# A change to a kernel

A Trainium2 kernel in Tile for eight cores. Each change is traced through the code before it is run; then its result is given, and at the end why.

## The inputs

From the reference program:

~~~python
kernel_name = 'mk_prb_d1_jaxref_r4_2d4126'
~~~

The reference program's inputs, by name, type and shape, before any split over the cores:

~~~text
L0_attn_x: bfloat16 [8, 512, 256]
L0_attn_W_q: bfloat16 [256, 256]
L0_attn_b_q: bfloat16 [256]
L0_attn_W_k: bfloat16 [256, 256]
L0_attn_b_k: bfloat16 [256]
L0_attn_W_v: bfloat16 [256, 256]
L0_attn_b_v: bfloat16 [256]
L0_attn_W_o: bfloat16 [256, 256]
L0_attn_b_o: bfloat16 [256]
L0_attn_rel_k_table: bfloat16 [5, 16]
L0_attn_rel_v_table: bfloat16 [5, 16]
L0_ffn_W_r: bfloat16 [256, 256]
L0_ffn_W_k: bfloat16 [256, 256]
L0_ffn_W_v: bfloat16 [256, 256]
L0_ffn_mu_r: bfloat16 [256]
L0_ffn_mu_k: bfloat16 [256]
~~~

## The kernel

This version passes the check below.

~~~python
import math
import ml_dtypes
import numpy as np
import concourse.replica_groups as rg
from concourse import bass, mybir
from concourse.libnrt import PhysicalAddress
ET = mybir.EngineType
AF = mybir.ActivationFunctionType
ALU = mybir.AluOpType
BF = mybir.dt.bfloat16
F32 = mybir.dt.float32
NCORES = 8
NJ = 4
LIMIT = 41472.0
ORDER = """
warm bn0 mab ag0 sq0 bn1 rc0 ag1 xn0 sq1 tbl bcol rc1 tr0 xn1 eT0 tr1 ebc bn3 K0 eT1 xb1 ag3 Q0 bn2 Q1 eK0 qA0
vb D0 ag2 V0 eQ1 qB0 qA1 K1 rs2 eV0 SC0 SC1 E0 eK1 rvd qB1 xb3 misc xn3 xn2 E1 wtv emisc qf0 SC2 R tr2 ewv M0
E2 gR SC3 pdA0 eT2 pdA1 E3 M1 Q2 ma0 xd AV0 dgA M3 eQ2 K2 peA AV1 xmr0 SC4 pem M2 SC5 qA2 E4 wtr eK2 V2 mm0
qB2 E5 wtk ewr SC6 xmr1 M4 md0 sk0 E6 SC7 ma1 rr00 nr0 eV2 rr01 E7 mm1 SC8 nm0 rr10 xmk0 E8 rr11 AV4 M5 M6 SC9
ewk AV5 pdB0 th0 AV2 pdB1 SC10 E9 sk1 xmk1 AV3 md1 dgB sQ1 th1 kk00 ma2 M8 peB SC11 M7 ma3 E10 kk01 nr1 kk10
sQ0 kk11 nm1 E11 mm2 gmm ek0 SC12 AV8 mm3 E12 AV11 gr1 AV6 ek1 AV10 gtr xb2 SC13 AV7 gr2 E13 SC14 M9 M12 kv1
E14 kv0 eF1 M13 xb0 SC15 eF0 ot1 pz1 E15 SC16 ifV AV9 eO1 ot0 md2 eO0 E16 SC17 nr2 pj1 nm2 pz0 pj0 yo1 E17 M16
SC18 yo0 ot2 pz2 AV13 eO2 E18 AV15 X1 SC19 M17 pj2 X0 E19 AV16 yo2 AV17 AV14 AV12 X2 md30 AV18 nr30 md31 AV19
nm30 nr31 ot30 pz3 nm31 eO30 ot31 pj30 eO31 pj31 yo3 X3
"""
NC_ = 128 + 8 + 2 + 2
def input_shard_spec():
    return {"L0_attn_x": (("core_a", "core_b", "hbm"), None, None)}
def _consts():
    c = np.zeros((128, NC_), np.float32)
    p = np.arange(128)
    c[p, p] = 1.0
    c[p, 128 + p // 16] = 1.0
    c[:, 136] = (p // 16) % 2 == 0
    c[:, 137] = (p // 16) % 2 == 1
    c[0, 138:140] = -1.0
    c[1, 138] = 1.0
    c[2, 139] = 1.0
    return c.astype(ml_dtypes.bfloat16)
def _mask():
    m = (np.arange(128) // 16) % 2 == 0
    return np.repeat(m[:, None], 512, axis=1).astype(ml_dtypes.bfloat16)
def _addr(arm, rank):
    base = arm.logical - arm.logical % NCORES
    return PhysicalAddress.from_phys(rg.logical_to_physical_core_id(base + rank, trn_type="TRN2"))
def kernel(tc, ins, outs):
    nc = tc.nc
    x, out = ins["L0_attn_x"], outs[0]
    W = {k: ins["L0_attn_W_" + k] for k in "qkvo"}
    B = {k: ins["L0_attn_b_" + k] for k in "qkvo"}
    FW = {k: ins["L0_ffn_W_" + k] for k in "rkv"}
    mu = {k: ins["L0_ffn_mu_" + k] for k in "rk"}
    rk, rv = ins["L0_attn_rel_k_table"], ins["L0_attn_rel_v_table"]
    cdram = nc.inline_tensor(_consts(), name="kconsts")
    mdram = nc.inline_tensor(_mask(), name="kmask")
    V, S, G, T = nc.vector, nc.scalar, nc.gpsimd, nc.tensor
    with (
        tc.sbuf_pool(name="sb", bufs=1) as sb,
        tc.psum_pool(name="pss", bufs=2) as pss,
        tc.psum_pool(name="pso", bufs=1) as pso,
        tc.psum_pool(name="psm", bufs=3) as psm,
        tc.manual_schedule(),
    ):
        def tl(shape, name, dt=BF):
            return sb.tile(shape, dt, name=name)
        def pm(shape, name, dt=F32):
            return psm.tile(shape, dt, name=name, tag="m")
        every = [tl([128, NCORES, 256], f"every{j}") for j in range(NJ)]
        Y = [tl([128, 256], f"y{j}") for j in range(NJ)]
        X = tl([128, 4, 256], "X")
        cst = tl([128, NC_], "cst")
        rows = tl([1, 2, 256], "rows")
        bvb, bob, rvb = tl([128, 256], "bvb"), tl([128, 256], "bob"), tl([128, 48], "rvb")
        rkrep = tl([5, 8, 16], "rkrep")
        w = {k: tl([128, 2, 256], "w" + k) for k in "qkvo"}
        fw = {k: tl([128, 2, 256], "fw" + k) for k in "rkv"}
        ident, b8, D = cst[:, 0:128], cst[:, 128:136], cst[0:5, 138:140]
        xv = x[0].rearrange("(j p) c -> p j c", p=128)
        def ld(e, t, src):
            e.dma_start(out=t, in_=src)
        def wsrc(a):
            return a[:, :].rearrange("(a p) d -> p a d", p=128)
        def row(e, i, src):
            ld(e, rows[:, i], src[:].unsqueeze(0))
        ones = tl([128, 512], "ones")
        bq = tl([128, 2, 128], "bq")
        V.memset(bq[:], 0.0)
        maskA = tl([128, 2, 256], "maskA")
        S.preload_act_table_set("sqrt_and_others")
        ld(nc.sync, X[:, 0], xv[:, 0])
        ld(nc.scalar, cst[:], cdram[:, :])
        ld(nc.sync, X[:, 1], xv[:, 1])
        ld(nc.sync, w["k"][:], wsrc(W["k"]))
        ld(nc.sync, w["q"][:], wsrc(W["q"]))
        ld(nc.sync, X[:, 2:4], xv[:, 2:4])
        ld(nc.scalar, maskA[:].rearrange("p a b -> p (a b)"), mdram[:, :])
        ld(G, bq[0:1].rearrange("p a b -> p (a b)"), B["q"][:].unsqueeze(0))
        ld(nc.sync, w["v"][:], wsrc(W["v"]))
        ld(nc.sync, bvb[:], B["v"][:].unsqueeze(0).to_broadcast([128, 256]))
        ld(nc.sync, rvb[:], rv[0:3, :].rearrange("r d -> (r d)").unsqueeze(0).to_broadcast([128, 48]))
        ld(nc.sync, bob[:], B["o"][:].unsqueeze(0).to_broadcast([128, 256]))
        ld(nc.sync, fw["r"][:], wsrc(FW["r"]))
        ld(nc.sync, fw["k"][:], wsrc(FW["k"]))
        row(nc.sync, 0, mu["r"])
        row(nc.sync, 1, mu["k"])
        ld(nc.sync, rkrep[:], rk[:, :].unsqueeze(1).to_broadcast([5, 8, 16]))
        ld(nc.sync, fw["v"][:], wsrc(FW["v"]))
        wov = W["o"][:, :].rearrange("(t g r) d -> t r g d", t=2, g=2)
        for t in range(2):
            ld(nc.sync, w["o"][64 * t : 64 * t + 64], wov[t])
        with tc.collective(
            replica_groups=[list(range(NCORES))], shared_outs=[e[:] for e in every], sems=NJ
        ) as cc:
            xnT = tl([128, 2, 514], "xnT")
            KT = tl([128, 2, 514], "KT")
            QAB = tl([128, 2, 2, 512], "QAB")
            VV = tl([128, 4, 2, 16, 17], "VV")
            eps = tl([128, 1], "eps", F32)
            vb = tl([128, 16, 16], "vb")
            nhalf = tl([128, 2], "nhalf", F32)
            okm = tl([128, 2, 128], "okm", mybir.dt.uint16)
            rvd = tl([128, 2, 17], "rvd")
            OT = tl([128, 4, 2, 128], "OT")
            warm = tl([128, 512], "warm")
            V.memset(warm[:], 0.0)
            V.memset(ones[:], 1.0)
            V.memset(eps[:], 1e-5)
            G.memset(nhalf[:], -0.5)
            G.memset(xnT[:, :, 0:2], 0.0)
            G.memset(KT[:, :, 0:2], 0.0)
            G.memset(VV[:, :, 1, :, 16:17], 1.0)
            G.memset(VV[0:1, 0, 0], 0.0)
            G.memset(rvd[:, :, 16:17], 0.0)
            G.memset(okm[:], 1)
            G.memset(OT[:], 0.0)
            def warmup(n):
                ps = pss.tile([128, 2, 512], F32, name="pswarm", tag="s")
                for i in range(n):
                    T.matmul(ps[:, i % 2], lhsT=warm[:, 0:128], rhs=warm[:], start=True, stop=True, skip_group_check=True)
            st = tl([128, 4, 6], "st", F32)
            mv = tl([128, 4, 2], "mv", F32)
            ve = tl([128, 4], "ve", F32)
            rstd = tl([128, 4], "rstd", F32)
            nmr = tl([128, 4], "nmr", F32)
            xn = tl([128, 4, 256], "xn")
            def stats(j):
                V.bn_stats(st[:, j], X[:, j])
                V.bn_aggr(mv[:, j], st[:, j])
            def rs(j0, n):
                s = slice(j0, j0 + n)
                G.tensor_scalar(ve[:, s], mv[:, s, 1], 1e-5, None, ALU.add)
                G.tensor_tensor(rstd[:, s], ve[:, s], nhalf[:, 0:n], ALU.pow)
            def rs_act(j):
                S.activation(ve[:, j : j + 1], mv[:, j, 1:2], AF.Sqrt, bias=eps[:])
            def xnorm(j):
                V.tensor_scalar(xn[:, j], X[:, j], mv[:, j, 0:1], rstd[:, j : j + 1], ALU.subtract, ALU.mult)
            def xnorm_act(j):
                G.tensor_scalar(nmr[:, j : j + 1], mv[:, j, 0:1], rstd[:, j : j + 1], -1.0, ALU.mult, ALU.mult)
                S.activation(xn[:, j], X[:, j], AF.Identity, bias=nmr[:, j : j + 1], scale=rstd[:, j : j + 1])
            psT_ = {}
            def tr(j0, n):
                ps = psT_[j0] = pm([128, 2, n * 128], "psT", BF)
                for j in range(j0, j0 + n):
                    for c in range(2):
                        T.transpose(
                            ps[:, c, 128 * (j - j0) : 128 * (j - j0) + 128], xn[:, j, 128 * c : 128 * c + 128], ident
                        )
            def eT(j0, n):
                V.tensor_copy(xnT[:, :, 2 + 128 * j0 : 2 + 128 * (j0 + n)], psT_[j0][:])
            mAB = tl([128, 2], "mAB", F32)
            def qk_mm(nm, j0, n):
                biased = nm == "q" and j0 == 0
                qk_tile(nm, j0, n)
                ps = ps_[nm, j0]
                for t in range(2):
                    if biased:
                        T.matmul(
                            ps[:, t], lhsT=bq[:, t], rhs=ones[:, 0 : 128 * n], start=(t == 0), stop=False,
                            skip_group_check=True,
                        )
                    for c in range(2):
                        T.matmul(
                            ps[:, t], lhsT=w[nm][:, c, 128 * t : 128 * t + 128],
                            rhs=xnT[:, c, 2 + 128 * j0 : 2 + 128 * (j0 + n)],
                            start=(not biased and c == 0 and t == 0), stop=(c == 1), skip_group_check=True,
                        )
            bcol = tl([128, 2], "bcol", F32)
            def bcol_pe():
                ps = ps_["bcol"] = pm([128, 2], "psbc")
                for t in range(2):
                    T.matmul(
                        ps[:, t : t + 1], lhsT=bq[:, t], rhs=ones[:, 0:1], start=(t == 0), stop=True, skip_group_check=True
                    )
            def e_bcol():
                V.tensor_copy(bcol[:], ps_["bcol"][:])
            Qf = tl([128, 2, 512], "Qf")
            ps_ = {}
            def qk_tile(nm, j0, n):
                if j0 == 0:
                    if "qk0" not in ps_:
                        ps_["qk0"] = pss.tile([128, 2, 512], F32, name="psqk0", tag="s")
                    ps_[nm, j0] = ps_["qk0"][:, "kq".index(nm), 0:256].rearrange("p (a b) -> p a b", a=2)
                else:
                    ps_[nm, j0] = pm([128, 2, 128 * n], "ps" + nm)[:]
            def qk_pe(nm, j0, n):
                qk_mm(nm, j0, n)
            def ev_k(j0, n):
                s = slice(2 + 128 * j0, 2 + 128 * (j0 + n))
                V.tensor_copy(KT[:, :, s], ps_["k", j0])
            def ev_q(j0, n):
                s = slice(128 * j0, 128 * (j0 + n))
                V.tensor_tensor(
                    Qf[:, :, s], ps_["q", j0], bcol[:].unsqueeze(2).to_broadcast([128, 2, 128 * n]), ALU.add
                )
            def q_a(j0, n):
                s = slice(128 * j0, 128 * (j0 + n))
                V.tensor_tensor(QAB[:, 0, :, s], Qf[:, :, s], maskA[:, :, 0 : 128 * n], ALU.mult)
            def q_b(j0, n):
                s = slice(128 * j0, 128 * (j0 + n))
                V.tensor_tensor(QAB[:, 1, :, s], Qf[:, :, s], QAB[:, 0, :, s], ALU.subtract)
            U = [(0, 0, 0), (0, 0, 1)]
            U += [(1, 1, 0), (1, 1, 1), (0, 1, 0), (0, 1, 1)]
            U += [(k, 2, t) for k in (2, 1, 0) for t in range(2)]
            U += [(k, 3, t) for t in range(2) for k in (3, 2, 0, 1)]
            PT = {u: tl([128, 8, 128], f"PT{u[0]}{u[1]}{u[2]}") for u in U}
            pst_ = {}
            def score(u):
                k, j, gp = u
                ps = pss.tile([128, 2, 2, 256], F32, name="pssc", tag="s")
                for t in range(2):
                    for b in range(2):
                        r = 64 * gp + 32 * b
                        T.matmul(
                            ps[:, b, t],
                            lhsT=KT[r : r + 32, t, 2 + 128 * k : 130 + 128 * k],
                            rhs=QAB[r : r + 32, :, t, 128 * j : 128 * j + 128],
                            start=True, stop=True, skip_group_check=True,
                        )
                pst_[u] = ps
            def expu(u):
                k, j, gp = u
                S.activation(
                    PT[u][:].rearrange("p h q -> p (h q)"), pst_[u][:].rearrange("p b t x -> p (b t x)"), AF.Exp, scale=0.25
                )
            def maskp(u):
                k, j, gp = u
                if k == j:
                    G.affine_select(
                        PT[u][:], PT[u][:], [[0, 8], [1, 128]], ALU.is_ge, 0.0, base=-2, channel_multiplier=-1
                    )
                elif k == j - 1:
                    a = PT[u][96:128, :, 0:1]
                    G.affine_select(a, a, [[0, 8], [0, 1]], ALU.is_ge, 0.0, base=30, channel_multiplier=-1)
            po = {}
            def av(u):
                k, j, gp = u
                first = j not in po
                if first:
                    po[j] = pso.tile([128, 272], F32, name="po", tag="o")
                for t in range(2):
                    for b in range(2):
                        for e in range(2):
                            h = 8 * gp + 4 * t + 2 * b + e
                            T.matmul(
                                po[j][:, 17 * h : 17 * h + 17], lhsT=PT[u][:, 4 * b + 2 * t + e],
                                rhs=VV[:, k, 1, h], start=(first and t + b + e == 0), stop=False,
                                skip_group_check=True,
                            )
            def av_md(j, gp=None):
                hs = slice(0, 16) if gp is None else slice(8 * gp, 8 * gp + 8)
                for m in range(2):
                    T.matmul(
                        po[j][:, 17 * hs.start : 17 * hs.stop], lhsT=ident,
                        rhs=md[:, j, m, hs].rearrange("p h d -> p (h d)"),
                        start=False, stop=(m == 1), skip_group_check=True,
                    )
            def hperm(a):
                return a.rearrange("p (t g r) -> p g t r", t=2, g=2)
            def vproj(jp):
                ps = ps_["v", jp] = pm([128, 2, 256], "psv")
                for jj in range(2):
                    j = 2 * jp + jj
                    for c in range(2):
                        T.matmul(
                            ps[:, jj], lhsT=xnT[:, c, 2 + 128 * j : 130 + 128 * j], rhs=hperm(w["v"][:, c]),
                            start=(c == 0), stop=(c == 1),
                        )
            def eV(jp):
                ps = ps_["v", jp]
                V.tensor_tensor(
                    VV[:, 2 * jp : 2 * jp + 2, 1, :, 0:16], ps[:].rearrange("p j (h d) -> p j h d", d=16),
                    vb[:].unsqueeze(1).to_broadcast([128, 2, 16, 16]), ALU.add,
                )
                j0 = 2 * jp
                nc.sync.dma_start(out=VV[1:128, j0 : j0 + 2, 0], in_=VV[0:127, j0 : j0 + 2, 1])
                lo = max(j0, 1)
                nc.sync.dma_start(out=VV[0:1, lo : j0 + 2, 0], in_=VV[127:128, lo - 1 : j0 + 1, 1])
            rd = tl([128, 6], "rd", F32)
            R = tl([128, 2, 8], "R")
            def misc_b():
                ps = ps_["misc"] = pm([128, 8], "psmisc")
                T.matmul(ps[:, 0:2], lhsT=rkrep[:].rearrange("r h d -> r (h d)"), rhs=D, start=True, stop=True)
                for wi in range(2):
                    for c in range(2):
                        T.matmul(
                            ps[:, 2 + 2 * wi + c : 3 + 2 * wi + c], lhsT=rows[:, wi, 128 * c : 128 * c + 128],
                            rhs=ones[0:1, 0:1], start=True, stop=True,
                        )
            def e_misc():
                V.tensor_copy(rd[:], ps_["misc"][:, 0:6])
            def mk_R():
                for m in range(2):
                    V.tensor_scalar(R[:, m], b8, rd[:, m : m + 1], None, ALU.mult)
            pd = tl([128, 2, 2, 512], "pd")
            pe = tl([128, 4, 2, 16], "pe")
            md = tl([128, 4, 2, 16, 17], "md")
            def pdm(hf, m):
                s = slice(256 * hf, 256 * hf + 256)
                V.tensor_tensor(
                    pd[:, m, :, s], Qf[:, :, s], KT[:, :, 1 + m + 256 * hf : 257 + m + 256 * hf], ALU.mult
                )
            def diag_j(ps, s, first=True):
                for t in range(2):
                    o = ps.rearrange("p m (g t r) -> p t m g r", g=2, t=2)[:, t]
                    T.matmul(
                        o, lhsT=Qf[:, t, s], rhs=R[:].rearrange("p m (g r) -> p m g r", g=2), start=(first and t == 0), stop=False,
                        skip_group_check=True,
                    )
                    for m in range(2):
                        T.matmul(o[:, m], lhsT=pd[:, m, t, s], rhs=b8, start=False, stop=True, skip_group_check=True)
            def diag_pe(hf):
                ps = ps_["pst", hf] = pm([128, 2, 2, 16], "pst")
                for jj in range(2):
                    j = 2 * hf + jj
                    diag_j(ps[:, jj], slice(128 * j, 128 * j + 128), jj == 0)
            def pexp(hf):
                S.activation(pe[:, 2 * hf : 2 * hf + 2], ps_["pst", hf][:], AF.Exp, scale=0.25)
            def md_add(j):
                V.tensor_tensor(md[:, j], VV[:, j], rvd[:].unsqueeze(2).to_broadcast([128, 2, 16, 17]), ALU.add)
            def md_mul(j):
                G.tensor_tensor(md[:, j], md[:, j], pe[:, j].unsqueeze(3).to_broadcast([128, 2, 16, 17]), ALU.mult)
            rl = tl([128, 4, 16], "rl", F32)
            On = tl([128, 4, 16, 16], "On")
            def pov(j):
                return po[j][:].rearrange("p (h d) -> p h d", d=17)
            def nrec(j, hs):
                V.reciprocal(rl[:, j, hs], pov(j)[:, hs, 16])
            def nmul(j, hs):
                V.tensor_tensor(
                    On[:, j, hs], pov(j)[:, hs, 0:16],
                    rl[:, j, hs].unsqueeze(2).to_broadcast([128, hs.stop - hs.start, 16]), ALU.mult,
                )
            def ot(j, cs):
                ps = ps_["ot", j, cs[0]] = pm([128, len(cs), 128], "pot", BF)
                for i, c in enumerate(cs):
                    T.transpose(ps[:, i], On[:, j, 8 * c : 8 * c + 8, :].rearrange("p h d -> p (h d)"), ident)
            def eO(j, cs):
                n = len(cs)
                V.copy_predicated(OT[:, j, cs[0] : cs[0] + n], okm[:, 0:n], ps_["ot", j, cs[0]][:])
            py = {}
            xb = tl([128, 4, 256], "xb")
            def xbias(j):
                G.tensor_tensor(xb[:, j], X[:, j], bob[:], ALU.add)
            def proj0(j):
                py[j] = pm([128, 256], "py")
                T.matmul(py[j][:], lhsT=ident, rhs=xb[:, j], start=True, stop=False)
            def proj(j, cs):
                for c in cs:
                    T.matmul(py[j][:], lhsT=OT[:, j, c], rhs=w["o"][:, c], start=False, stop=(c == 1))
            def yout(j):
                V.tensor_tensor(Y[j][:], py[j][:], F[:, j], ALU.add)
            ov = out[:, :, :].rearrange("b (j p) c -> j p b c", p=128)
            def exchange(j):
                for arm in tc.SwitchCoreId(engines=[ET.Pool, ET.SP], n=128):
                    rank = arm.logical % NCORES
                    root = _addr(arm, 0)
                    if rank != 0:
                        mask = rg.get_dma_mask_from_physical(arm.pa.phys, root.phys)
                        cc.remote_dma(
                            every[j][:, rank, :], Y[j][:], remote_sem=cc.sems[j],
                            pid=root.pnc, routing_id=root.rid, dma_engine_mask=mask,
                        )
                    else:
                        if j == 0:
                            cc.wait_entry_barrier(synchronizes=[])
                        n = 0
                        for r in range(1, NCORES):
                            src = _addr(arm, r)
                            n += bin(rg.get_dma_mask_from_physical(src.phys, arm.pa.phys)).count("1")
                        nc.sync.dma_start(out=ov[j][:, 0], in_=Y[j][:])
                        cc.wait_inc(cc.sems[j], n, acquire=[every[j][:]])
                        nc.sync.dma_start(out=ov[j][:, 1:8], in_=every[j][:, 1:8])
            wT = tl([128, 2, 2, 256], "wT")
            xd = tl([128, 2, 512], "xd")
            xm = tl([128, 2, 2, 512], "xm")
            wvT = tl([128, 2, 256], "wvT")
            th = tl([128, 4, 256], "th")
            ka = tl([128, 2, 512], "ka")
            kr = tl([128, 2, 512], "kr")
            F = tl([128, 4, 256], "F")
            def wtr(nm):
                ps = ps_["w", nm] = pm([128, 2, 256], "pswt", BF)
                for a in range(2):
                    for c in range(2):
                        T.transpose(ps[:, c, 128 * a : 128 * a + 128], fw[nm][:, a, 128 * c : 128 * c + 128], ident)
            def e_wv():
                V.tensor_scalar(wvT[:], ps_["w", "v"][:], 0.5, None, ALU.mult)
            def e_w(nm):
                V.tensor_copy(wT[:, "rk".index(nm)], ps_["w", nm][:])
            def xdiff():
                V.tensor_tensor(xd[:], xnT[:, :, 2:514], xnT[:, :, 1:513], ALU.subtract)
            def xmix(nm, c):
                wi = "rk".index(nm)
                V.scalar_tensor_tensor(
                    xm[:, wi, c], xd[:, c], rd[:, 2 + 2 * wi + c : 3 + 2 * wi + c], xnT[:, c, 1:513], ALU.mult, ALU.add
                )
            def ffn_r(jp, jj):
                if jj == 0:
                    ps_["r", jp] = pm([128, 2, 256], "psr")
                s = slice(256 * jp + 128 * jj, 256 * jp + 128 * jj + 128)
                for c in range(2):
                    T.matmul(ps_["r", jp][:, jj], lhsT=xm[:, 0, c, s], rhs=wT[:, 0, c], start=(c == 0), stop=(c == 1))
            def th_(jp):
                S.activation(th[:, 2 * jp : 2 * jp + 2], ps_["r", jp][:], AF.Tanh, scale=0.5)
            def ffn_k(dch, c):
                if c == 0:
                    ps_["kk", dch] = pm([128, 512], "psk")
                T.matmul(
                    ps_["kk", dch][:], lhsT=wT[:, 1, c, 128 * dch : 128 * dch + 128], rhs=xm[:, 1, c],
                    start=(c == 0), stop=(c == 1),
                )
            def e_k(dch):
                ps = ps_["kk", dch][:]
                V.tensor_scalar(kr[:, dch], ps, 0.0, None, ALU.max)
                V.tensor_tensor(ka[:, dch], kr[:, dch], kr[:, dch], ALU.mult)
            def ffn_v(jp):
                ps = ps_["kv", jp] = pm([128, 2, 256], "pskv")
                for jj in range(2):
                    j = 2 * jp + jj
                    for dch in range(2):
                        T.matmul(
                            ps[:, jj], lhsT=ka[:, dch, 128 * j : 128 * j + 128], rhs=wvT[:, dch],
                            start=(dch == 0), stop=(dch == 1),
                        )
            def eF(jp):
                V.scalar_tensor_tensor(
                    F[:, 2 * jp : 2 * jp + 2], th[:, 2 * jp : 2 * jp + 2], 1.0, ps_["kv", jp][:], ALU.add, ALU.mult
                )
            def vbias():
                for t in range(2):
                    G.tensor_tensor(
                        vb[:].rearrange("p (g t r) d -> p g t r d", g=2, t=2)[:, :, t],
                        bvb[:].rearrange("p (t g r d) -> p t g r d", t=2, g=2, d=16)[:, t],
                        rvb[:, 0:16].unsqueeze(1).unsqueeze(1).to_broadcast([128, 2, 4, 16]), ALU.add,
                    )
            def rvdiff():
                G.tensor_tensor(
                    rvd[:, :, 0:16], rvb[:, 16:48].rearrange("p (m d) -> p m d", m=2),
                    rvb[:, 0:16].unsqueeze(1).to_broadcast([128, 2, 16]), ALU.subtract,
                )
            def qf0():
                G.tensor_tensor(Qf[:, :, 0:128], QAB[:, 0, :, 0:128], QAB[:, 1, :, 0:128], ALU.add)
            sqk = tl([128, 2, 2, 512], "sqk")
            R2 = tl([128, 16], "R2")
            red = tl([128, 3], "red")
            m3 = tl([1, 3], "m3", F32)
            bound = tl([1, 1], "bound", F32)
            safe = tl([1, 1], "safe", mybir.dt.int32)
            def sq_k(t):
                G.tensor_tensor(sqk[:, 1, t], KT[:, t, 2:514], KT[:, t, 2:514], ALU.mult)
            def sq_q(t):
                V.tensor_tensor(sqk[:, 0, t], Qf[:, t], Qf[:, t], ALU.mult)
            def g_rel():
                r = R[:].rearrange("p m h -> p (m h)")
                V.tensor_tensor(R2[:], r, r, ALU.mult)
            def g_norms():
                ps = ps_["gn"] = pm([128, 3, 4, 16], "psgn")
                T.matmul(
                    ps[:, 2], lhsT=ones[:, 0:128], rhs=R2[:].unsqueeze(1).to_broadcast([128, 4, 16]),
                    start=True, stop=True, skip_group_check=True,
                )
                for i in range(2):
                    for t in range(2):
                        for j in range(4):
                            T.matmul(
                                ps[:, i, j, 8 * t : 8 * t + 8], lhsT=sqk[:, i, t, 128 * j : 128 * j + 128], rhs=b8,
                                start=False, stop=True, skip_group_check=True,
                            )
            def g_max():
                V.tensor_reduce(red[:], ps_["gn"][:].rearrange("p a j h -> p a (j h)"), mybir.AxisListType.X, ALU.max)
            scr_ = {}
            def g_tr():
                scr_["t"] = pm([128, 512], "psgt")
                ps = ps_["gt"] = scr_["t"][0:1, 0:384].rearrange("p (a k) -> p a k", a=3)
                for i in range(3):
                    T.matmul(
                        ps[:, i], lhsT=red[:, i : i + 1], rhs=ident, start=(i == 0), stop=True, skip_group_check=True
                    )
            def g_flag():
                V.tensor_reduce(m3[:], ps_["gt"], mybir.AxisListType.X, ALU.max)
                V.scalar_tensor_tensor(bound[:], m3[:, 1:2], m3[:, 2:3], m3[:, 0:1], ALU.add, ALU.mult)
                V.tensor_scalar(safe[:], bound[:], LIMIT, None, ALU.is_le)
            def slow_path():
                dsc, Z, ebase = tl([128, 2, 16], "dsc", F32), tl([128, 514], "Z", F32), tl([128, 514], "ebase", F32)
                mx, ls, P = tl([128, 1], "mx", F32), tl([128, 1], "ls", F32), tl([128, 512], "Pslow")
                PTs, dv, o1 = tl([128, 4, 128], "PTs"), tl([128, 2, 16], "dv", F32), tl([128, 16], "o1", F32)
                o2, b8f, qm = tl([128, 16, 16], "o2"), tl([128, 8], "b8f", F32), tl([128, 128], "qm")
                vj, nm = tl([128, 2, 16, 17], "vj"), tl([128, 896], "nmask", F32)
                scr = scr_["t"]
                G.memset(ebase[:], math.e)
                G.memset(nm[:], 0.0)
                G.affine_select(nm[:], nm[:], [[-1, 896]], ALU.is_ge, -1e30, base=382, channel_multiplier=1)
                G.tensor_copy(b8f[:], b8)
                with tc.For_i(0, 4, 1, hint_engines=(), name="slowj") as j:
                    s = bass.ds(j * 128, 128)
                    ps = scr[:, 0:32].rearrange("p (m h) -> p m h", m=2)
                    diag_j(ps, s)
                    V.tensor_copy(dsc[:], ps)
                    V.tensor_copy(vj[:], VV[:, bass.ds(j, 1)].rearrange("p j m h d -> p (j m) h d"))
                    with tc.If(j == 0):
                        V.memset(dsc[0:1, 0], -1e30)
                    V.tensor_tensor(
                        vj[:, :, :, 0:16], vj[:, :, :, 0:16],
                        rvd[:, :, 0:16].unsqueeze(2).to_broadcast([128, 2, 16, 16]), ALU.add,
                    )
                    with tc.For_i(0, 4, 1, hint_engines=(), name="slowh") as r2:
                        for g in range(2):
                            for t in range(2):
                                h0 = 8 * g + 4 * t
                                hd = bass.ds(r2 + h0, 1)
                                V.tensor_scalar(qm[:], Qf[:, t, s], b8f[:, bass.ds(r2 + 4 * g, 1)], None, ALU.mult)
                                T.matmul(scr[:], lhsT=qm[:], rhs=KT[:, t, 2:514], start=True, stop=True)
                                V.scalar_tensor_tensor(
                                    Z[:, 0:512], scr[:], 0.25, nm[:, bass.ds(384 - j * 128, 512)], ALU.mult, ALU.add
                                )
                                V.tensor_scalar(
                                    Z[:, 512:514], dsc[:, :, hd].rearrange("p m h -> p (m h)"), 0.25, None, ALU.mult
                                )
                                V.tensor_reduce(mx[:], Z[:], mybir.AxisListType.X, ALU.max)
                                V.tensor_scalar(Z[:], Z[:], mx[:], None, ALU.subtract)
                                G.tensor_tensor(Z[:], ebase[:], Z[:], ALU.pow)
                                V.tensor_reduce(ls[:], Z[:], mybir.AxisListType.X, ALU.add)
                                V.reciprocal(ls[:], ls[:])
                                V.tensor_scalar(Z[:], Z[:], ls[:], None, ALU.mult)
                                V.tensor_copy(P[:], Z[:, 0:512])
                                for k in range(4):
                                    ks = slice(128 * k, 128 * k + 128)
                                    T.matmul(
                                        scr[:, ks], lhsT=P[:, ks], rhs=ident, start=(k == 0), stop=True,
                                        skip_group_check=True,
                                    )
                                V.tensor_copy(PTs[:].rearrange("p k q -> p (k q)"), scr[:])
                                pa = scr[:, 0:16]
                                for k in range(4):
                                    T.matmul(
                                        pa, lhsT=PTs[:, k],
                                        rhs=VV[:, k, 1, hd, 0:16].rearrange("p h d -> p (h d)"), start=(k == 0), stop=(k == 3),
                                    )
                                V.tensor_copy(dv[:], vj[:, :, hd, 0:16].rearrange("p m h d -> p m (h d)"))
                                V.scalar_tensor_tensor(o1[:], dv[:, 0], Z[:, 512:513], pa, ALU.mult, ALU.add)
                                V.scalar_tensor_tensor(
                                    o2[:, hd].rearrange("p h d -> p (h d)"), dv[:, 1], Z[:, 513:514], o1[:], ALU.mult, ALU.add
                                )
                    for c in range(2):
                        T.matmul(
                            scr[:, 128 * c : 128 * c + 128], lhsT=o2[:, 8 * c : 8 * c + 8].rearrange("p h d -> p (h d)"),
                            rhs=ident, start=(c == 0), stop=True, skip_group_check=True,
                        )
                    V.tensor_copy(OT[:, bass.ds(j, 1)].rearrange("p j c q -> p (j c q)"), scr[:, 0:256])
                G.memset(okm[:], 0)
            def guard():
                r = nc.values_load(
                    safe[:], min_val=0, max_val=1, skip_runtime_bounds_check_because="a comparison writes it: 0 or 1",
                )
                with tc.If(r != 1, preferred_fallthrough_block=True, name="slow"):
                    slow_path()
            def dummy(n):
                ps = pm([128, 512], "psdum")
                for i in range(n):
                    T.matmul(ps[:], lhsT=warm[:, 0:128], rhs=warm[:], start=True, stop=True, skip_group_check=True)
            allh = slice(0, 16)
            hh = (slice(0, 8), slice(8, 16))
            def qmask0(e):
                def f():
                    S.activation(QAB[:, e, :, 0:128], ps_["q", 0], AF.Copy, scale=mAB[:, e : e + 1])
                return f
            ops = {
                "warm": lambda: warmup(7),
                "mab": lambda: V.tensor_copy(mAB[:], cst[:, 136:138]),
                "tbl": lambda: S.preload_act_table_set("exp_and_others"),
                "bcol": bcol_pe, "ebc": e_bcol, "rs2": lambda: rs(2, 2),
                "vb": vbias, "rvd": rvdiff, "misc": misc_b, "emisc": e_misc, "R": mk_R, "qf0": qf0,
                "dgA": lambda: diag_pe(0), "dgB": lambda: diag_pe(1), "peA": lambda: pexp(0), "peB": lambda: pexp(1),
                "pem": lambda: G.memset(pe[0:1, 0, 0], 0.0),
                "wtr": lambda: wtr("r"), "wtk": lambda: wtr("k"), "wtv": lambda: wtr("v"), "ewv": e_wv,
                "ewr": lambda: e_w("r"), "ewk": lambda: e_w("k"), "xd": xdiff,
                "qA0": qmask0(0), "qB0": qmask0(1),
                "qA1": lambda: q_a(1, 1), "qB1": lambda: q_b(1, 1), "qA2": lambda: q_a(2, 2), "qB2": lambda: q_b(2, 2),
            }
            def add(name, fn, *a):
                ops[name] = lambda: fn(*a)
            for j in range(4):
                add(f"bn{j}", V.bn_stats, st[:, j], X[:, j])
                add(f"ag{j}", V.bn_aggr, mv[:, j], st[:, j])
                add(f"xn{j}", xnorm, j)
                add(f"ma{j}", md_add, j)
                add(f"mm{j}", md_mul, j)
                add(f"pz{j}", proj0, j)
                add(f"xb{j}", xbias, j)
                add(f"yo{j}", yout, j)
                add(f"X{j}", exchange, j)
            for j in range(3):
                add(f"md{j}", av_md, j)
                add(f"nr{j}", nrec, j, allh)
                add(f"nm{j}", nmul, j, allh)
                add(f"ot{j}", ot, j, [0, 1])
                add(f"eO{j}", eO, j, [0, 1])
                add(f"pj{j}", proj, j, [0, 1])
            for g in range(2):
                add(f"md3{g}", av_md, 3, g)
                add(f"nr3{g}", nrec, 3, hh[g])
                add(f"nm3{g}", nmul, 3, hh[g])
                add(f"ot3{g}", ot, 3, [g])
                add(f"eO3{g}", eO, 3, [g])
                add(f"pj3{g}", proj, 3, [g])
                add(f"sq{g}", rs_act, g)
                add(f"rc{g}", V.reciprocal, rstd[:, g : g + 1], ve[:, g : g + 1])
                add(f"xmr{g}", xmix, "r", g)
                add(f"xmk{g}", xmix, "k", g)
                add(f"V{2 * g}", vproj, g)
                add(f"eV{2 * g}", eV, g)
                add(f"pdA{g}", pdm, 0, g)
                add(f"pdB{g}", pdm, 1, g)
                for h in range(2):
                    add(f"kk{g}{h}", ffn_k, g, h)
                    add(f"rr{g}{h}", ffn_r, g, h)
                add(f"ek{g}", e_k, g)
                add(f"th{g}", th_, g)
                add(f"kv{g}", ffn_v, g)
                add(f"eF{g}", eF, g)
            for i, (j, n) in enumerate([(0, 1), (1, 1), (2, 2)]):
                add(f"tr{i}", tr, j, n)
                add(f"eT{i}", eT, j, n)
                for c in "kq":
                    add(f"{c.upper()}{i}", qk_pe, c, j, n)
                add(f"eK{i}", ev_k, j, n)
                add(f"eQ{i}", ev_q, j, n)
            for i, u in enumerate(U):
                add(f"SC{i}", score, u)
                add(f"E{i}", expu, u)
                add(f"M{i}", maskp, u)
                add(f"AV{i}", av, u)
            for t in range(2):
                add(f"sk{t}", sq_k, t)
                add(f"sQ{t}", sq_q, t)
            ops.update(gR=g_rel, gmm=g_norms, gr1=g_max, gtr=g_tr, gr2=g_flag, ifV=guard)
            for i in range(10):
                add(f"D{i}", dummy, 1)
            for name in ORDER.split():
                ops[name]()
~~~

## The check

Each version is built for the chip and then run in the instruction-level simulator with its race detector on. The run must end, and the outputs must be finite and agree with the reference within bounds. A version can fail by a data race, a semaphore race, a deadlock, NaN or inf, wrong values, a read of memory that it has not written, or a refusal by the build. The simulator fills memory that was never written with NaN and refuses most reads of bytes that still belong to an earlier tile. Tile gives a tile its slot at its first write; tiles of one tag take their slots in the order in which the code first writes them, while other ready work may be reordered; a deadlock over slots is found when the kernel is built.

## Change 1, to the kernel above

~~~diff
--- before.py
+++ after.py
@@ -13,15 +13,15 @@
 NJ = 4
 LIMIT = 41472.0
 ORDER = """
-warm bn0 mab ag0 sq0 bn1 rc0 ag1 xn0 sq1 tbl bcol rc1 tr0 xn1 eT0 tr1 ebc bn3 K0 eT1 xb1 ag3 Q0 bn2 Q1 eK0 qA0
-vb D0 ag2 V0 eQ1 qB0 qA1 K1 rs2 eV0 SC0 SC1 E0 eK1 rvd qB1 xb3 misc xn3 xn2 E1 wtv emisc qf0 SC2 R tr2 ewv M0
-E2 gR SC3 pdA0 eT2 pdA1 E3 M1 Q2 ma0 xd AV0 dgA M3 eQ2 K2 peA AV1 xmr0 SC4 pem M2 SC5 qA2 E4 wtr eK2 V2 mm0
-qB2 E5 wtk ewr SC6 xmr1 M4 md0 sk0 E6 SC7 ma1 rr00 nr0 eV2 rr01 E7 mm1 SC8 nm0 rr10 xmk0 E8 rr11 AV4 M5 M6 SC9
-ewk AV5 pdB0 th0 AV2 pdB1 SC10 E9 sk1 xmk1 AV3 md1 dgB sQ1 th1 kk00 ma2 M8 peB SC11 M7 ma3 E10 kk01 nr1 kk10
-sQ0 kk11 nm1 E11 mm2 gmm ek0 SC12 AV8 mm3 E12 AV11 gr1 AV6 ek1 AV10 gtr xb2 SC13 AV7 gr2 E13 SC14 M9 M12 kv1
-E14 kv0 eF1 M13 xb0 SC15 eF0 ot1 pz1 E15 SC16 ifV AV9 eO1 ot0 md2 eO0 E16 SC17 nr2 pj1 nm2 pz0 pj0 yo1 E17 M16
-SC18 yo0 ot2 pz2 AV13 eO2 E18 AV15 X1 SC19 M17 pj2 X0 E19 AV16 yo2 AV17 AV14 AV12 X2 md30 AV18 nr30 md31 AV19
-nm30 nr31 ot30 pz3 nm31 eO30 ot31 pj30 eO31 pj31 yo3 X3
+warm bn0 ag0 mab sq0 bn1 rc0 ag1 xn0 sq1 tbl bcol rc1 tr0 xn1 eT0 tr1 ebc bn2 K0 eT1 ag2 Q0 bn3 vb K1 eK0 qA0
+V0 ag3 eK1 qB0 Q1 rs2 eV0 D1 SC0 SC1 eQ1 E0 misc rvd xn3 D0 xn2 qf0 qA1 E1 tr2 emisc qB1 wtv xb3 R SC2 pdA1
+eT2 xb2 SC3 E2 pdA0 Q2 M1 ewv ma0 dgA E3 eQ2 wtr M2 SC4 ewr peA K2 sQ0 E4 qA2 SC5 xb1 eK2 wtk pem E5 M0 V2 qB2
+pdB0 SC6 ewk mm0 SC7 xd E6 AV0 AV1 pdB1 sk1 xmr1 E7 md0 SC8 xmr0 dgB E8 M4 SC9 M7 nr0 xmk0 rr00 rr01 E9 nm0
+SC10 M5 M6 eV2 AV4 E10 AV5 AV2 xmk1 rr10 M9 rr11 sk0 gR peB SC11 sQ1 th0 ma1 kk10 th1 kk11 mm1 SC12 E11 ek1
+gmm kk00 E12 M8 SC13 M3 gr1 ma2 kk01 E13 ma3 gtr SC14 ek0 M12 AV3 E14 md1 SC15 mm3 gr2 kv1 E15 SC16 nr1 M13
+eF1 mm2 kv0 E16 nm1 ot0 SC17 eF0 xb0 AV8 E17 AV9 ifV AV10 eO0 M16 AV7 pz0 AV11 pj0 AV6 M17 yo0 md2 SC18 X0 nr2
+SC19 nm2 E18 ot1 pz1 ot2 eO1 AV13 AV17 E19 eO2 AV18 pj1 pz2 pj2 yo1 AV14 yo2 AV15 X1 AV12 md30 X2 md31 AV19
+nr30 AV16 nm30 nr31 ot30 pz3 nm31 eO30 ot31 pj30 eO31 pj31 yo3 X3
 """
 NC_ = 128 + 8 + 2 + 2
 def input_shard_spec():
@@ -93,17 +93,17 @@
         ld(nc.sync, w["k"][:], wsrc(W["k"]))
         ld(nc.sync, w["q"][:], wsrc(W["q"]))
         ld(nc.sync, X[:, 2:4], xv[:, 2:4])
-        ld(nc.scalar, maskA[:].rearrange("p a b -> p (a b)"), mdram[:, :])
         ld(G, bq[0:1].rearrange("p a b -> p (a b)"), B["q"][:].unsqueeze(0))
         ld(nc.sync, w["v"][:], wsrc(W["v"]))
+        ld(nc.sync, maskA[:].rearrange("p a b -> p (a b)"), mdram[:, :])
         ld(nc.sync, bvb[:], B["v"][:].unsqueeze(0).to_broadcast([128, 256]))
         ld(nc.sync, rvb[:], rv[0:3, :].rearrange("r d -> (r d)").unsqueeze(0).to_broadcast([128, 48]))
-        ld(nc.sync, bob[:], B["o"][:].unsqueeze(0).to_broadcast([128, 256]))
+        ld(nc.sync, rkrep[:], rk[:, :].unsqueeze(1).to_broadcast([5, 8, 16]))
+        row(nc.sync, 0, mu["r"])
+        row(nc.sync, 1, mu["k"])
         ld(nc.sync, fw["r"][:], wsrc(FW["r"]))
         ld(nc.sync, fw["k"][:], wsrc(FW["k"]))
-        row(nc.sync, 0, mu["r"])
-        row(nc.sync, 1, mu["k"])
-        ld(nc.sync, rkrep[:], rk[:, :].unsqueeze(1).to_broadcast([5, 8, 16]))
+        ld(nc.sync, bob[:], B["o"][:].unsqueeze(0).to_broadcast([128, 256]))
         ld(nc.sync, fw["v"][:], wsrc(FW["v"]))
         wov = W["o"][:, :].rearrange("(t g r) d -> t r g d", t=2, g=2)
         for t in range(2):
~~~

### Trace

1. Diff, hunk by hunk.
- Hunk 1 rewrites `ORDER`. It moves operations among the PE, DVE, ACT and Pool streams. It touches slots of tags "s" (2), "m" (3) and "o" (1), `PT`, `md`, `VV`, `Qf`, `QAB`, `OT`, and the order of `X0` and `X1`.
- Hunk 2 moves the `maskA` load from `nc.scalar` to `nc.sync`, behind `w["v"]`. It also moves `rkrep`, both `rows` and `bob` within the sync queue.

2. Do all names exist and does every needed operation remain? `ops` defines D0 to D9, and the text uses D0 and D1. E0 to E19 and SC0 to SC19 all appear. AV appears as 0, 1, 4, 5, 2, 3, 8, 9, 10, 7, 11, 6, 13, 17, 18, 14, 15, 12, 19, 16, which is all twenty. Masks are needed where k == j (U 0, 1, 2, 3, 6, 7, 12, 16) and where k == j-1 (4, 5, 8, 9, 13, 17), and all fourteen appear. xb0 to xb3, ma0 to ma3, mm0 to mm3, both sk, both sQ, all four rr, all four kk, and four each of pz, yo and X are present. Nothing needed was dropped.

3. Loads. After the move each of `maskA`, `bob`, `rkrep`, `rows[:, 0]`, `rows[:, 1]` is still loaded once, ahead of the collective body. The `maskA` shapes are unchanged, `[128, 512]` on both sides, and it is a plain copy from SP. Its first reader is `qA1` on DVE, later in program order, so Tile gives it a wait.

4. Head of the order. `ag0` precedes `sq0`; `sq0` precedes `rc0`; `rc0` precedes `xn0`; `sq1` precedes `tbl` and `rc1`. Could `rs2` read a missing `mv`? It reads `mv[:, 2:4, 1]`, with bn2, ag2, bn3 and ag3 all before it. `xn3 xn2` follow `rs2`, and `tr2` follows both. K1 and V0 read `xnT` of block 1, and `eT1` stands before both.

5. Do projection reads find their data? `vb` precedes `eV0`. `ebc` precedes `eQ1`, the first reader of `bcol`. `qA0` and `qB0` scale by `mAB`, written by `mab`. `qf0` adds the two `QAB` halves after `qB0`. `qA1` and `qB1` follow `eQ1` and precede SC2, the first score of j=1. For j=2,3, `qA2`, `eK2` and `qB2` all precede SC6, U[6] = (2,2,0).

6. Tag "s", two slots: pswarm, psqk0, SC0, SC1, and on. SC0 takes pswarm's slot, which has no reader. SC1 needs psqk0 finished; its readers `eK0`, `qA0`, `qB0` stand before SC0. From there SCn needs E(n-2): SC2 follows E0, SC3 follows E1, SC10 follows E8, SC11 follows E9, SC18 follows E16, SC19 follows E17. No score stands ahead of the exponential that frees its slot.

7. Tag "m", three slots, first part. bcol, tr0 and tr1 fill all three; `eT0`, `ebc`, `eT1` come before K1. K1, V0, Q1 fill the three again. D1 is next, and `eK1` and `eV0` already stand before it. `misc` comes after `eQ1`. D0 and tr2 find room beside misc. wtv is beside tr2, since `emisc` has run. Q2 follows `eT2`; dgA follows `ewv`; wtr follows `eQ2`; K2 follows `ewr` and `peA`; wtk follows `eK2`; V2 sits beside wtk.

8. Tag "m", middle, the tightest stretch. V2 is live until `eV2`, so dgB (until `peB`) and rr00 (until `th0`) make three. The next tile is rr10; does `eV2` stand before it? The text reads `M6 eV2 AV4 E10 AV5 AV2 xmk1 rr10`, so it does. kk10 follows `peB` and `th0`. gmm follows `th1` and `ek1`, and kk00 sits beside it. gtr follows `gr1`, so the live tiles are kk0 and psgt. kv1 follows `ek0`; `eF1` frees it before kv0. ot0 makes three: psgt, kv0, pot.

9. Tag "m", end. `eF0` frees kv0. psgt's last use is inside `guard`, at `ifV`. `eO0` frees ot0, and pz0 lives until `yo0`. Then `ot1 pz1 ot2` fill three slots, and `eO1 AV13 AV17 E19 eO2` come before pz2. After that come py1, py2 and one free slot; `yo1` and `yo2` precede ot30. Then ot30 and pz3 are live, and `eO30` precedes ot31. No cycle arises.

10. Tag "o", one slot. po[1] is first written by AV4, after `nm0`. po[2] is first written by AV8, after `nm1`. po[3] is first written by AV13, after `nm2`. Each of those has gp=0, so `first` gives the start flag on head 0. The Trainium skill's PSUM page says such a start clears the bits of the whole bank; nothing in that po was written earlier, so no partial sum is lost.

11. Are sums complete when read? For j=0, AV0, AV1 and md0 precede nr0. For j=1, AV4, 5, 2, 3 and md1 precede nr1. For j=2, AV8, 9, 10, 7, 11, 6 and md2 precede nr2. For j=3, heads 0 to 7 need AV12 to 15 and md30, and all precede nr30. Heads 8 to 15 need AV16 to 19 and md31; `md31 AV19 nr30 AV16 nm30 nr31` puts AV16 after nr30 but before nr31. nr30 reads only within columns 0 to 135, AV16 writes columns 136 to 271. This is the same bank on DVE and PE, and Tile's same-bank tracking orders them. AV16 uses start=False on columns whose bits AV17 set, so it adds even after md31's stop flag; the skill says the last-matmul flag has no observable effect.

12. Exponentials, masks and `md`. Every M follows its E, and every AV follows its M; close cases are M0 with AV0 (`E5 M0 ... AV0`), M3 with AV3, M8 with AV8 and M17 with AV17. `mm0` follows `ma0`, `peA` and `pem`. `mm1` follows `ma1`. `mm3` and `mm2` follow `peB` and their own adds. `ma2` and `ma3` read `VV` after `eV2` and its shift DMAs. dgA has pdA0, pdA1 and R before it; dgB has pdB0 and pdB1.

13. FFN and guard flag. rr00 follows xmr0, xmr1 and ewr. kk10 reads `xm[:, 1, 0]` from xmk0, and kk11 follows xmk1. gmm follows sk0, sk1, sQ0, sQ1 and gR; sQ0 follows `eQ2` and `qf0`. gr1, gtr, gr2 and ifV keep their order. Could an `eO` now run before `ifV`, letting the slow path be overwritten or overwrite good data? eO0 is the first and stands after `ifV`, so `okm` and `OT` stay ordered.

14. Exchange. The order is now X0, X1, X2, X3. The root takes `cc.wait_entry_barrier` at j == 0, now ahead of every `wait_inc`. Each j has its own semaphore, `every[j]` and `Y[j]`, so a sender that runs ahead cannot fill another count. yo0 precedes X0, yo1 precedes X1 and yo2 precedes X2. F is ready through eF0 and eF1. SP waits at the root hold back nothing that the senders need.

15. Weighing. No use before its writer, no slot cycle and no lost accumulation was found. The riskiest new access is AV16, writing po[3] between nr30 and nr31, closed by same-bank ordering and by nr31 standing after it. Next is the full "m" pool at rr00, closed by `eV2` before `rr10`. The hidden part is the builder's handling of the collective's entry barrier, where the new order is the plainer one. The forecast is a pass.

Verdict before the run: it passes the check (chance of passing: 90 in 100).

### Result

The version passed the check.

## Why change 1 passed

A near version deadlocked:

~~~text
concourse.bass_interp.DeadlockException: Deadlock detected!
Tile py_700 (needed by I-701, InstMatmult from kernel.py::366) is waiting for a slot of tag 'm' of pool 'psm' (bufs=3); all of that tag's slots are held by pot_643, pot_696, psgt_623.
If the tiles on a line above must be live at the same time, raise bufs= for their tag or give some of them another tag.
Core 0, ins I-703, InstMatmult from kernel.py::233 deadlocked waiting for instruction I-701, InstMatmult from kernel.py::366 to start in instruction I-703
Core 0, ins I-704, InstMatmult from kernel.py::233 deadlocked waiting for instruction I-703, InstMatmult from kernel.py::233 to start in instruction I-704
[cut]
~~~

From that version to this one (the hunks that bear on the fault; one other is left out):

~~~diff
--- before.py
+++ after.py
@@ -14,13 +14,13 @@
 LIMIT = 41472.0
 ORDER = """
-warm bn0 mab ag0 sq0 bn1 rc0 ag1 xn0 sq1 tbl bcol rc1 tr0 xn1 eT0 tr1 bn2 K0 ebc eT1 xb1 ag2 Q0 bn3 Q1 eK0 qA0
-vb K1 ag3 V0 eQ1 qB0 eK1 rs2 SC0 qA1 eV0 SC1 E0 qB1 xb0 xn3 misc xn2 E1 wtv qf0 emisc SC2 R ewv tr2 M0 E2 pdA1
-SC3 eT2 pdA0 M1 Q2 E3 xd dgA eQ2 SC4 xb3 peA SC5 xmr1 E4 M3 wtr K2 qA2 ewr E5 wtk pem eK2 M4 AV0 rvd AV1 M2 V2
-qB2 ma0 SC6 xmr0 mm0 SC7 E6 xmk1 rr00 rr01 sk1 E7 ewk md0 pdB0 SC8 nr0 rr10 sQ1 th0 M5 rr11 nm0 M7 SC9 E8 xmk0
-AV4 AV5 AV3 eV2 sk0 E9 AV2 SC10 sQ0 kk10 gR E10 kk11 pdB1 M9 kk00 M8 ma1 M6 SC11 ek1 th1 kk01 SC12 E11 mm1 dgB
-ek0 gmm peB E12 SC13 xb2 md1 gr1 ma3 kv1 E13 M12 ma2 kv0 nr1 eF1 gtr mm2 SC14 nm1 SC15 gr2 E14 ot1 AV8 M13
-AV11 mm3 AV6 eF0 E15 AV10 SC16 AV7 ot0 E16 pz0 SC17 ifV AV9 eO0 E17 md2 M16 eO1 SC18 nr2 pj0 nm2 E18 pz1 SC19
-yo0 M17 ot2 pj1 X0 eO2 E19 pz2 AV13 yo1 AV18 pj2 X1 AV16 yo2 AV12 AV15 AV14 X2 md30 md31 AV19 nr30 AV17 nm30
-nr31 ot30 pz3 nm31 eO30 ot31 pj30 eO31 pj31 yo3 X3
+warm bn0 ag0 mab sq0 bn1 rc0 ag1 xn0 sq1 tbl bcol rc1 tr0 xn1 eT0 tr1 ebc bn2 K0 eT1 ag2 Q0 bn3 vb K1 eK0 qA0
+V0 ag3 eK1 qB0 Q1 rs2 eV0 D1 SC0 SC1 eQ1 E0 misc rvd xn3 D0 xn2 qf0 qA1 E1 tr2 emisc qB1 wtv xb3 R SC2 pdA1
+eT2 xb2 SC3 E2 pdA0 Q2 M1 ewv ma0 dgA E3 eQ2 wtr M2 SC4 ewr peA K2 sQ0 E4 qA2 SC5 xb1 eK2 wtk pem E5 M0 V2 qB2
+pdB0 SC6 ewk mm0 SC7 xd E6 AV0 AV1 pdB1 sk1 xmr1 E7 md0 SC8 xmr0 dgB E8 M4 SC9 M7 nr0 xmk0 rr00 rr01 E9 nm0
+SC10 M5 M6 eV2 AV4 E10 AV5 AV2 xmk1 rr10 M9 rr11 sk0 gR peB SC11 sQ1 th0 ma1 kk10 th1 kk11 mm1 SC12 E11 ek1
+gmm kk00 E12 M8 SC13 M3 gr1 ma2 kk01 E13 ma3 gtr SC14 ek0 M12 AV3 E14 md1 SC15 mm3 gr2 kv1 E15 SC16 nr1 M13
+eF1 mm2 kv0 E16 nm1 ot0 SC17 eF0 xb0 AV8 E17 AV9 ifV AV10 eO0 M16 AV7 pz0 AV11 pj0 AV6 M17 yo0 md2 SC18 X0 nr2
+SC19 nm2 E18 ot1 pz1 ot2 eO1 AV13 AV17 E19 eO2 AV18 pj1 pz2 pj2 yo1 AV14 yo2 AV15 X1 AV12 md30 X2 md31 AV19
+nr30 AV16 nm30 nr31 ot30 pz3 nm31 eO30 ot31 pj30 eO31 pj31 yo3 X3
 """
 NC_ = 128 + 8 + 2 + 2
~~~

The place that decides is tag `m` (`bufs=3`) around `ifV`. `gtr` takes `psgt`, which stays held until `guard`, because `slow_path` uses `scr_["t"]`. The slow path also has TensorE matmuls and writes `OT`, and `eO0` stands after `ifV`. An `m` tile first written by TensorE before `ifV` therefore cannot wait for a slot that only `ifV` or a later `eO` releases.

In the passing order, `ot0 SC17 eF0 xb0 AV8 E17 AV9 ifV AV10 eO0 M16 AV7 pz0`, only `psgt` and one `pot` are held at `ifV` once `eF0` has freed `pskv`. `pz0` follows both `ifV` and `eO0`.

The near version had `ot1 ... ot0 E16 pz0 SC17 ifV AV9 eO0 ... eO1`. Its message names exactly those holders: `pot_643` (ot1), `pot_696` (ot0) and `psgt_623`, with `py_700` (pz0) waiting; no other `pot` or `py` tile is first written before `ifV` in that order. All three releases lie at or behind `ifV`, which TensorE reaches only after pz0. I-703 and I-704 are likely SC17's matmuls queued behind it.

The kernel before the change, with `ot1 pz1 ... ifV`, held one `pot`, one `py` and `psgt`, which is exactly three. The rule comes from the message (slots per tag) and the code's order.

The trace in hindsight. The forecast was right. Steps 8 and 9 decide it: they count psgt, kv0 and pot as three, and place `eO0` before pz0. They never say that `ifV` itself blocks TensorE, nor that no `m` tile is first written between `ot0` and `ifV`, and step 15 ranks AV16 and the pool at rr00 as the risks without naming this place.

Step 7 overcounts twice, by the code's order. "bcol, tr0 and tr1 fill all three": `eT0` stands before `tr1`, so two tiles are live there (bcol, tr1). "K1, V0, Q1 fill the three again": `eK1` stands before `Q1`, so two are live (V0, Q1). Neither error changes the outcome.

The pass settles for the checker the entry barrier, which step 15 left to the builder's handling, and agrees with step 15's own closing of AV16. The chip was not run.

To carry over. When a fixed order is rearranged around a conditional that uses TensorE and keeps a pooled tile alive, count the slots held on reaching it, and check that no tile first written before it needs a release that stands after it.
